# A change to a kernel

A Trainium2 kernel in raw Bass. Each change is traced through the code before it is run; then its result is given, and at the end why.

## The kernel

This version passes the check below. Parts that the changes do not touch are left out, as marked.

~~~python
import concourse.bass as bass
from concourse import mybir
from contextlib import ExitStack
F32, BF16, I32, U8 = mybir.dt.float32, mybir.dt.bfloat16, mybir.dt.int32, mybir.dt.uint8
ALU = mybir.AluOpType
ACT = mybir.ActivationFunctionType
AX = mybir.AxisListType
P = 128
NT = 16
BN = P * NT
GT = 8
ET = 8
HT = 4
D = 64
H = 128
DE = 32
EPS = 1e-5
# ... lines 18 to 23 stand in the diff
        self.nb = -(-nodes // BN) + 1
        self.nb += self.nb % 2
        self.tiles = self.nb * NT
        self.etiles = self.nb * ET
        assert self.etiles * P >= edges
        self.ix_columns = -(-self.etiles // IX) * IX
        self.rows = self.nb * BN
        assert nodes < self.rows - BN
        self.pad_node = (self.nb - 1) * BN
        self.wide = -(-(self.tiles + NT) // P) * P
def build(nc, z, a, out):
    ctx = ExitStack()
    NB = z.nb
    def sb(name, shape, dt=F32):
        return ctx.enter_context(nc.sbuf_tensor(name, shape, dt))
    def dram(name, shape, dt=F32):
        return nc.dram_tensor(name, shape, dt).ap()
    sets = [[ctx.enter_context(nc.semaphore(f"set{k}_{i}")) for i in range((78, 66)[k])] for k in range(2)]
    names, current = {}, [0]
    soft, base, first = {}, {}, [0]
# ... lines 44 to 46 left out
    def S(name):
        if name in POOL_DMAS:
            key = kept(name)
            if key not in soft:
                soft[key] = ctx.enter_context(nc.semaphore(key))
            return soft[key]
        if name not in names:
            names[name] = sets[current[0]][len(names)]
        return names[name]
# ... lines 56 to 63 left out
    def start_at_one(sp, semaphores):
        for s in semaphores:
            sp.sem_clear(s)
            sp.sem_inc(s, 1)
    def now(uses):
        return uses + (1 + first[0])
    def before(uses):
        return uses + first[0]
    def landed(name, uses, dmas=1):
        return uses * (16 * dmas) + (16 * dmas + since(name))
    s1_t, n1_t = dram("s1_t", [z.rows, H]), dram("n1_t", [z.rows, H])
    s2_t, n2_t = dram("s2_t", [z.rows, D]), dram("n2_t", [z.rows, D])
    x1_t, y1_t, y2_t = (dram(n, [z.rows, D]) for n in ("x1_t", "y1_t", "y2_t"))
# ... lines 77 to 97 stand in the diff
    w0 = sb("w0", [P, H])
    w1 = sb("w1", [P, 2 * H])
    w2 = sb("w2", [P, H])
    wg1, wg2, wi1, wi2 = (sb(n, [P, P]) for n in ("wg1", "wg2", "wi1", "wi2"))
    wm1 = sb("wm1", [P, H])
    wm1e = sb("wm1e", [P, H])
    wm2 = sb("wm2", [P, P])
    wu1, wu2 = sb("wu1", [P, H]), sb("wu2", [P, P])
    b0c, bg1c, bi1c, bm1c, bu1c = (sb(n, [P, 1]) for n in ("b0c", "bg1c", "bi1c", "bm1c", "bu1c"))
    b1r, b2r, bg2r, bi2r, bm2r, bu2r = (
        sb(n, [P, w]) for n, w in (("b1r", H), ("b2r", D), ("bg2r", D), ("bi2r", D), ("bm2r", D), ("bu2r", D)))
    ps_all = ctx.enter_context(nc.psum_tensor("ps_all", [P, 8 * 512], F32))
# ... lines 110 to 117 stand in the diff
    load_b = [work(f"load_b{u}", NT * D * 4) for u in range(2)]
    store_a = [work(f"store_a{u}", NT * H * 4) for u in range(2)]
    store_b = [work(f"store_b{u}", NT * H * 4) for u in range(2)]
# ... lines 121 to 124 left out
    bytes8 = [sb(f"bytes8_{u}", [P, HOT], U8) for u in range(2)]
# ... lines 126 to 128 left out
    def setup():
        pro = ExitStack()
        def tb(name, shape, dt=F32):
            return pro.enter_context(nc.sbuf_tensor(name, shape, dt))
# ... lines 133 to 135 left out
        def part(n, dt=I32):
            v = ring_i[:, used[0]:used[0] + n]
            used[0] += n
            assert used[0] <= RING_H
            return v if dt == I32 else v.bitcast(dt)
        src_i, dst_i, nxt_i = part(E), part(E), part(E)
        t_i, u_i, v_i = part(E), part(E), part(E)
        hi_f, lo_f, gt_f = part(E, F32), part(E, F32), part(E, F32)
# ... lines 144 to 161 stand in the diff
        NW = z.wide // P
        with nc.Block() as block:
            n_loads = [0]
            @block.sync
            def _(sp):
# ... lines 167 to 192 left out
                    load(b[0:D, :], col(n))
                    load(b[D:P, :], col(n))
                for b, n in ((b1r, "L0_gnn_b1"), (b2r, "L0_gnn_b2"), (bg2r, "L1_gnn_b2"), (bi2r, "L2_gnn_b2"),
# ... lines 196 to 220 stand in the diff
                pool.memset(tri[:, :], 1.0).then_inc(S("poolc"), 1)
                pool.wait_ge(S("poolc"), 1)
                pool.affine_select(out=tri[:, :], in_=tri[:, :], compare_op=ALU.is_gt, fill=0.0, base=0,
# ... lines 224 to 226 left out
                pool.affine_select(out=ident[:, :], in_=ident[:, :], compare_op=ALU.not_equal, fill=1.0, base=0,
                                   pattern=[[-1, P]], channel_multiplier=1).then_inc(S("poolc"), 1)
                pool.iota(iota_i[:, :], pattern=[[1, P]], base=0, channel_multiplier=0).then_inc(S("iotas"), 1)
# ... lines 230 to 236 stand in the diff
                        pool.wait_ge(S("winf"), c - 1)
                    for k, ix in enumerate((kw, kw2)):
                        pool.indirect_dma_start(
                            out=win_g[:, c % 2, k, :], out_offset=None, in_=a["dst_rows"],
                            in_offset=bass.IndirectOffsetOnAxis(ap=ix[:, c:c + 1], axis=0)).then_inc(S(f"wing{c % 2}"), 16)
            @block.vector
            def _(ve):
                k = [0]
                def step(ins):
                    k[0] += 1
                    ins.then_inc(S("chain"), 1)
                    ve.wait_ge(S("chain"), k[0])
                V = nc.vector
                for w in (wg1, wg2, wi1, wi2, wm1e, wm2, wu2):
                    last = V.memset(w[:, :], 0.0)
                last.then_inc(S("zeroed"), 1)
# ... lines 253 to 281 left out
                for s in range(steps):
                    if s >= 2:
                        ve.wait_ge(S("hist"), s - 1)
                    for d, v in enumerate((hi_f, lo_f)):
                        V.tensor_tensor(oh[:, s % 2, d, :, :],
                                        i32_f.unsqueeze(1).to_broadcast([P, CH, 32]),
                                        v[:, s * CH:(s + 1) * CH].unsqueeze(2).to_broadcast([P, CH, 32]),
                                        ALU.is_equal).then_inc(S("ohs"), 1)
                ve.wait_ge(S("hist"), steps)
                C, INC, EXC, ENDS, A, B, CC, DD = range(8)
                step(V.tensor_copy(sc[:, C, :], ps[0][0:32, 0:32]))
                step(V.tensor_tensor_scan(sc[:, INC, :], ones[0:32, :], sc[:, C, :], 0.0, ALU.mult, ALU.add))
                V.tensor_copy(sc[:, 10, 0:1], sc[:, INC, 31:32]).then_inc(S("tot"), 1)
                ve.wait_ge(S("rowp"), 1)
                step(V.tensor_copy(sc[:, 10, 1:2], ps[1][0:32, 0:1]))
                step(V.tensor_scalar(sc[:, ENDS, :], sc[:, INC, :], sc[:, 10, 1:2], None, ALU.add))
                step(V.tensor_tensor(sc[:, EXC, :], sc[:, ENDS, :], sc[:, C, :], ALU.subtract))
# ... lines 299 to 306 stand in the diff
                step(V.tensor_scalar(sc[:, CC, :], sc[:, DD, :], float(2 * ET - 2), None, ALU.is_gt))
                step(V.tensor_tensor(sc[:, B, :], sc[:, B, :], sc[:, CC, :], ALU.add))
                step(V.tensor_scalar(sc[:, CC, :], sc[:, DD, :], float(-ET), None, ALU.is_lt))
                step(V.tensor_tensor(sc[:, B, :], sc[:, B, :], sc[:, CC, :], ALU.add))
                step(V.tensor_scalar(sc[:, CC, :], sc[:, 11, :], float(z.tiles - NT), None, ALU.is_lt))
                step(V.tensor_tensor(sc[:, B, :], sc[:, B, :], sc[:, CC, :], ALU.mult))
                step(V.tensor_reduce(viol[0:32, 1:2], sc[:, B, :], AX.X, ALU.add))
                V.tensor_tensor(viol[:, 2:3], viol[:, 0:1], viol[:, 1:2], ALU.add).then_inc(S("viol"), 1)
# ... lines 315 to 336 stand in the diff
                for s in range(steps):
                    pe.wait_ge(S("ohs"), 2 * s + 2)
                    for k in range(CH):
                        last = pe.matmul(ps[0][0:32, 0:32], oh[:, s % 2, 0, k, :], oh[:, s % 2, 1, k, :],
                                         start=(s + k == 0), stop=(s == steps - 1 and k == CH - 1))
                    last.then_inc(S("hist"), 1)
                pe.wait_ge(S("tot"), 1)
                pe.wait_ge(S("poolc"), 4)
                pe.matmul(ps[1][0:32, 0:1], tri[:, :], sc[:, 10, 0:1], start=True, stop=True).then_inc(S("rowp"), 1)
                pe.wait_ge(S("viol"), 1)
                pe.matmul(ps[2][0:1, 0:1], viol[:, 2:3], ones[:, 0:1], start=True, stop=True).then_inc(S("violp"), 1)
                for c in range(NW):
# ... lines 349 to 355 stand in the diff
    g_rows, g_old = work("g_rows", H * 4), work("g_old", H * 4)
    g_new, g_same, g_low = work("g_new", H * 4), work("g_same", P * 4), work("g_low", P * 4)
    g_mask = sb("g_mask", [P, P])
    g_dst = sb("g_dst", [P, P], I32)
# ... lines 360 to 362 left out
    class General:
        def __init__(self, sums, width, table=None, direct=None):
            self.sums, self.width, self.table, self.direct = sums, width, table, direct
        def sync(self, sp):
            W = self.width
            sp.wait_ge(S("g_zero"), now(0))
            with sp.Fori(0, z.nb) as m:
                sp.dma_start(block_of(self.sums, m, W), store_a[0][:, 0:NT * W]).then_inc(S("g_cleared"), 16)
            def tile(m, t):
                k = m * ET + t
                sp.wait_ge(S("g_same"), before(k))
                sp.dma_start(g_dst[:, :], a["dst_rows"][bass.ds(k, 1), :].rearrange("o e -> (o e)").partition_broadcast(P)).then_inc(S("g_dst"), 16)
# ... lines 375 to 381 left out
        def gpsimd(self, pool):
            W = self.width
# ... lines 384 to 406 left out
        def vector(self, ve):
            W = self.width
# ... lines 409 to 415 left out
                def step(ins):
                    c[0] += 1
                    ins.then_inc(S("g_chain"), 1)
                    ve.wait_ge(S("g_chain"), before(k * 6 + c[0]))
# ... lines 420 to 434 left out
        def tensor(self, pe):
            W = self.width
# ... lines 437 to 458 left out
    def bodies(eng, body, by=2, behind=2):
# ... lines 460 to 465 left out
    def exists(m):
        return not isinstance(m, int) or m < NB
# ... lines 468 to 478 left out
    def gather_pool(pool, table, W, pitch, parts):
        def block(m, v, i, c):
            if v % 4 == 0:
                pool.wait_ge(S("ix"), landed("ix", c))
            if not isinstance(m, int) or m >= 2:
                pool.wait_ge(S(f"rows{v % 2}"), landed(f"rows{v % 2}", i - 1, ET))
            n = ET // len(parts)
            for k, summed in enumerate(parts):
# ... lines 487 to 489 left out
                for t in range(k * n, k * n + n):
                    at = v * ET + t
                    pool.indirect_dma_start(
                        out=slot_rows(at, W, pitch), out_offset=None, in_=table,
                        in_offset=bass.IndirectOffsetOnAxis(ap=ix_now[:, at:at + 1], axis=0)).then_inc(S(f"rows{v % 2}"), 16)
        for m in range(min(RB, NB)):
            block(m, m, m // 2, m // 4)
        n = max(NB - RB, 0) // RB
        if n:
            with pool.Fori(1, n + 1) as it:
                for v in range(RB):
# ... lines 501 to 532 stand in the diff
    def tiles3(ap, W=D):
        return ap.rearrange("p (j w) -> p j w", w=W)
    def per_node(table, m, q):
        return table[:, bass.ds(m * NT + q * GT, GT)].unsqueeze(2).to_broadcast([P, GT, D])
    def row(b, W=D, n=GT):
# ... lines 538 to 540 left out
    def norm_center(ve, m, pre, act_groups=()):
        V = nc.vector
        for q in range(2):
            ve.wait_ge(S(f"pre{q}"), now(m))
            V.tensor_reduce(stat[:, q, 0, :], tiles3(pre(q)), AX.X, ALU.add).then_inc(S(f"rs{q}"), 1)
        for q in range(2):
# ... lines 547 to 549 left out
            V.tensor_scalar(stat[:, q, 1, :], stat[:, q, 0, :], -1.0 / D, None, ALU.mult).then_inc(S(f"nm{q}"), 1)
# ... lines 551 to 555 left out
    def norm_square(act, m, q, pre, by_act=False, adds=False):
        A = nc.scalar
        if by_act:
            act.wait_ge(S(f"nm{q}"), now(m))
            for j in range(GT):
                last = A.activation(store_a[1][:, (NT + q * GT + j) * D:(NT + q * GT + j + 1) * D], pre(q)[:, j * D:(j + 1) * D], ACT.Square,
                                    bias=stat[:, q, 1, j:j + 1], accum_out=stat[:, q, 2, j:j + 1])
            last.then_inc(S(f"vs{q}"), 1)
        elif adds:
            act.wait_ge(S(f"xc{q}"), now(m))
            act.wait_ge(S(f"sd{q}"), before(m))
            for j in range(GT):
                last = A.activation(sq[q][:, j * D:(j + 1) * D], tmp[0][q][:, j * D:(j + 1) * D], ACT.Square,
# ... lines 569 to 578 left out
    def norm_apply(act, m, q, pre, to):
        act.wait_ge(S(f"shift{q}"), now(m))
        for j in range(GT):
            last = nc.scalar.activation(group(to, q)[:, j * D:(j + 1) * D], pre(q)[:, j * D:(j + 1) * D], ACT.Identity,
                                        bias=stat[:, q, 5, j:j + 1], scale=stat[:, q, 4, j:j + 1])
        last.then_inc(S(f"out{q}"), 1)
    def norm_var(ve, m, act_groups=()):
# ... lines 586 to 589 left out
    def norm_out(ve, m, to, act_groups=()):
        V = nc.vector
# ... lines 592 to 603 left out
    class Pass:
        ahead = 3
        double = True
        W = D
        pitch = D
# ... lines 609 to 625 left out
        def next_index(self, sp, m, i, v):
            if v % 4 == 2 and exists(m + 6):
                c = m // 4 if isinstance(m, int) else self.chunk
                for k in range(2):
                    name = f"{self.rows_signal}{k}"
                    sp.wait_ge(S(name), landed(name, i, self.rows_dmas))
                sp.wait_ge(S("ix"), landed("ix", c + 1, self.lists))
# ... lines 633 to 635 left out
        def sync_loop(self, sp, windows):
# ... lines 637 to 647 left out
            def next_inputs(m, u):
                if exists(m + 2):
                    for name in self.consumed:
                        sp.wait_ge(S(name), now(m))
                    self.load_block(sp, m + 2, u)
                    if not windows:
# ... lines 654 to 663 stand in the diff
                    self.sync_hot_first(sp, m, i, u)
                for table, buf, W, signals in self.stores:
                    for name in signals:
                        sp.wait_ge(S(name), now(m))
                    sp.dma_start(block_of(table, m, W), buf[u][:, 0:NT * W]).then_inc(S(f"put{u}"), 16)
# ... lines 669 to 687 left out
        def inputs_in(self, eng, i, u):
            eng.wait_ge(S(f"in{u}"), landed(f"in{u}", i, len(self.loads)))
        def stored(self, eng, i, u):
            eng.wait_ge(S(f"put{u}"), before(i * 16 * len(self.stores)))
        def sums_here(self, ve, m, i, u, q, windows):
            if windows:
                ve.wait_ge(S(f"agg{q}"), now(m))
# ... lines 695 to 702 stand in the diff
            return ps[q]
        def bank_free(self, pe, m, q):
            pe.wait_ge(S(f"mean{q}"), before(m))
        def collect(self, pe, m, i, u, q, places):
# ... lines 707 to 710 left out
            pe.wait_ge(S(f"hot{q}"), now(m))
            self.bank_free(pe, m, q)
            sums(pe, range(q * GT, q * GT + GT), lambda j, n: self.bank(u, q)[:, (j % GT) * D:(j % GT + n) * D],
                 D, self.hot_at(u), places).then_inc(S(f"agg{q}"), 1)
        def hot_at(self, u):
            return RING_D + u * HOT if self.double else RING_H
        hot_used = ("agg0", "agg1")
        from_kept = False
        tensor_behind = 2
        def hot(self, ve, m, u, q, windows):
            if windows and exists(m) and not self.from_kept:
# ... lines 722 to 728 stand in the diff
        def load_kept(self, sp, m, u):
            sp.dma_start(bytes8[u][:, :], kept_block(m)).then_inc(S(f"kept{u}"), 16)
        def load_kept_first(self, sp):
            for m in range(4):
                if m >= 2:
                    for q in range(2):
                        sp.wait_ge(S(f"hot{q}"), now(m - 2))
                self.load_kept(sp, m, m % 2)
        def load_kept_next(self, sp, m, u):
            if exists(m + 4):
                for q in range(2):
                    sp.wait_ge(S(f"hot{q}"), now(m + 2))
                self.load_kept(sp, m + 4, u)
        def widen_group(self, act, m, i, u, q, windows):
            if not windows or not exists(m):
                return
            act.wait_ge(S(f"kept{u}"), landed(f"kept{u}", i))
            if not isinstance(m, int) or m >= 2:
                act.wait_ge(S(self.hot_used[q]), before(m - 1))
            nc.scalar.activation(hot_matrices(self.hot_at(u), q), kept_matrices(u, q), ACT.Copy).then_inc(S(f"hot{q}"), 1)
# ... lines 749 to 811 left out
    def pair_transposes(pe, src, bank):
        for r in range(GT // 2):
            last = pe.transpose(bank[:, r * P:(r + 1) * P], src[:, r * P:(r + 1) * P], ident[:, :])
        return last
    def pair_products(pe, lhs, w, bank):
        for r in range(GT // 2):
            last = pe.matmul(bank[:, r * P:(r + 1) * P], lhs[:, r * P:(r + 1) * P], w[:, :], start=True, stop=True)
        return last
    class Sage2(Pass):
# ... lines 821 to 824 left out
            return ps[q + 6 * u]
        def bank_free(self, pe, m, q):
            if not isinstance(m, int) or m >= 2:
# ... lines 828 to 833 stand in the diff
        def load_kept_after(self, sp, back, m, u):
            for q in range(2):
                sp.wait_ge(S(f"hot{q}"), now(m - back))
# ... lines 837 to 842 left out
        def gather_in(self, ve, m, i, u, windows):
# ... lines 844 to 847 left out
            for q in range(2):
                agg = self.sums_here(ve, m, i, u, q, windows)
                ve.wait_ge(S(f"xc{q}"), before(m))
                V.tensor_tensor(tiles3(tmp[1][q][:, :]), tiles3(agg), per_node(invdeg, m, q), ALU.mult).then_inc(S(f"mean{q}"), 1)
# ... lines 852 to 966 left out
        def front(self, pe, m, i, u, windows, places=None):
# ... lines 968 to 984 left out
            self.front(pe, *later(m, i, u), windows, places)
    class Gcn2(Pass):
# ... lines 987 to 992 stand in the diff
            if not isinstance(m, int) or m >= 2:
                pe.wait_ge(S(f"mean{q}"), before(m - 1))
        def pre(self, u):
            return lambda q: (tmp[1], sq)[u][q][:, :]
        def take_block(self, ve, m, i, u, windows):
# ... lines 998 to 1005 left out
            for q in range(2):
                ve.wait_ge(S(f"mean{q}"), now(m))
                ve.wait_ge(S(f"out{q}"), before(m - 1) if exists_before(m) else before(0))
                V.tensor_tensor(tiles3(self.pre(u)(q)), tiles3(tmp[0][q][:, :]), per_node(dis, m, q), ALU.mult).then_inc(S(f"scaled{q}"), 1)
# ... lines 1010 to 1040 left out
                self.collect(pe, *later(m, i, u), 1, self.places(m + 1, 1))
            self.front(pe, *later(m, i, u), windows)
    class Gin(Pass):
# ... lines 1044 to 1049 stand in the diff
            self.inputs_in(ve, i, u)
            agg = self.sums_here(ve, m, i, u, q, windows)
            ve.wait_ge(S(f"tr{q}"), before(m))
            nc.vector.tensor_tensor(load_a[q][:, 0:GT * D], agg, group(load_b[u], q), ALU.add).then_inc(S(f"mean{q}"), 1)
        def vector(self, ve, m, i, u, windows):
# ... lines 1055 to 1057 left out
            for q in range(2):
                ve.wait_ge(S(f"mm{q}"), now(m))
                ve.wait_ge(S(f"out{q}"), before(m))
                V.tensor_tensor(tiles3(tmp[0][q][:, :]), tiles3(ps[6 + q]), row(bi2r), ALU.add).then_inc(S(f"sum{q}"), 1)
            for q in range(2):
                ve.wait_ge(S(f"last{q}"), now(m))
                V.scalar_tensor_tensor(tmp[1][q][:, :], group(load_b[u], q), 2.0, tmp[1][q][:, :], ALU.mult, ALU.add).then_inc(S(f"pre{q}"), 1)
# ... lines 1065 to 1123 left out
    CT = 4
    def tile_transposes(pe, src, bank):
        for r in range(CT):
            last = pe.transpose(bank[:, r * P:(r + 1) * P], src[:, r * P:(r + 1) * P], ident[:, :])
        return last
    def tile_products(pe, lhs, w, bank):
        for r in range(CT):
            last = pe.matmul(bank[:, r * P:(r + 1) * P], lhs[:, r * P:(r + 1) * P], w, start=True, stop=True)
        return last
    class Chunks(Pass):
# ... lines 1134 to 1140 stand in the diff
            if c == 0:
                self.rows_in(pe, i, u)
            if c % 2 == 0:
                pe.wait_ge(S(f"hot{c // 2}"), now(m))
            pe.wait_ge(S(f"mean{c}"), before(m))
            W = self.pitch
            sums(pe, range(c * CT, c * CT + CT), lambda j, n: ps[c][:, (j % CT) * W:(j % CT + n) * W],
                 W, self.hot_at(u), places).then_inc(S(f"agg{c}"), 1)
# ... lines 1149 to 1151 left out
        def tensor_loop(self, pe, windows):
# ... lines 1153 to 1156 left out
            bodies(pe, lambda m, i, u: self.tensor(pe, m, i, u, windows), by=TURN if windows else 2, behind=self.tensor_behind)
    class Sage0(Chunks):
        pitch = D + 1
        ahead = 2
# ... lines 1161 to 1166 stand in the diff
            if not exists(m):
                return
            V = nc.vector
            for c in (2 * q, 2 * q + 1):
                cols = lambda t: t[:, bass.ds(m * NT + c * CT, CT)]
                if windows:
                    ve.wait_ge(S(f"agg{c}"), now(m))
                    agg = tiles3(ps[c][:, 0:CT * (D + 1)], D + 1)
                    V.tensor_scalar(cols(deg).unsqueeze(2), agg[:, :, D:D + 1], 0.0, None, ALU.add).then_inc(S(f"deg{q}"), 1)
                    ve.wait_ge(S(f"deg{q}"), before(m * 2 + (c % 2 + 1)))
                    agg = agg[:, :, 0:D]
                else:
                    ve.wait_ge(S(f"sums{u}"), landed(f"sums{u}", i))
                    agg = tiles3(general_sums(u, D)[:, c * CT * D:(c + 1) * CT * D])
                V.tensor_scalar(stat[:, q, 0, 0:CT], cols(deg), 1.0, None, ALU.max).then_inc(S(f"least{q}"), 1)
                ve.wait_ge(S(f"least{q}"), before(m * 2 + (c % 2 + 1)))
                V.reciprocal(cols(invdeg), stat[:, q, 0, 0:CT]).then_inc(S(f"inv{q}"), 1)
                ve.wait_ge(S(f"inv{q}"), before(m * 2 + (c % 2 + 1)))
                ve.wait_ge(S(f"tr{c}"), before(m))
                V.tensor_tensor(tiles3(load_b[q][:, (c % 2) * CT * P:(c % 2 + 1) * CT * P], P)[:, :, D:P], agg,
                                cols(invdeg).unsqueeze(2).to_broadcast([P, CT, D]), ALU.mult).then_inc(S(f"mean{c}"), 1)
        def vector_loop(self, ve, windows):
# ... lines 1189 to 1195 stand in the diff
            V = nc.vector
            def own(c):
                ve.wait_ge(S(f"nmm{c}"), now(m))
                V.tensor_tensor(tiles3(store_a[u][:, c * 512:(c + 1) * 512], H), tiles3(ps[7], H), row(b1r, H, CT), ALU.add).then_inc(S(f"s1{c}"), 1)
# ... lines 1200 to 1208 left out
        def hot(self, ve, m, u, q, windows):
# ... lines 1210 to 1212 left out
        def narrow(self, act, m, i, u, q):
            act.wait_ge(S(f"hot{q}"), now(m))
            act.wait_ge(S(f"stow{u}"), before(i * 16))
            nc.scalar.activation(kept_matrices(u, q), hot_matrices(self.hot_at(u), q), ACT.Copy).then_inc(S(f"narrow{q}"), 1)
# ... lines 1217 to 1225 left out
        def scalar(self, act, m, i, u, windows):
            A = nc.scalar
# ... lines 1228 to 1294 left out
    class Sage1(Chunks):
        W = H
# ... lines 1297 to 1302 stand in the diff
        def take(self, ve, m, i, u, q, windows):
            if not exists(m):
                return
            self.inputs_in(ve, i, u)
            for c in (2 * q, 2 * q + 1):
# ... lines 1308 to 1310 left out
                else:
                    ve.wait_ge(S(f"sums{u}"), landed(f"sums{u}", i))
                    agg = general_sums(u, H)[:, c * 512:(c + 1) * 512]
                ve.wait_ge(S(f"tr{c}"), before(m))
                for r in range(CT):
                    last = nc.vector.scalar_tensor_tensor(
# ... lines 1317 to 1319 left out
                last.then_inc(S(f"mean{c}"), 1)
# ... lines 1321 to 1329 left out
        def scalar(self, act, m, i, u, windows):
            A = nc.scalar
# ... lines 1332 to 1363 left out
    class Messages(Pass):
        def emit(self):
            other = next_pass(self.number)
            gathered = store_a
            with nc.Block() as block:
# ... lines 1369 to 1402 left out
                def _(pool):
                    def general():
                        def body(m, v, c):
                            if v % 4 == 0:
                                pool.wait_ge(S("ix"), landed("ix", c, 2))
                            for h in range(2):
                                pool.wait_ge(S(f"tr{h}"), before(m))
                                gate(pool)
                                for t in range(HT):
                                    for k, ix in enumerate((ix_now, ix_dst)):
                                        to, at = t * P + k * D, v * ET + h * HT + t
# ... lines 1414 to 1468 left out
    class Update(Pass):
# ... lines 1470 to 1474 left out
        def pairs(self, u, h):
# ... lines 1476 to 1509 left out
        def gpsimd_windows(self, pool):
            def block(m, v, i, c):
# ... lines 1512 to 1519 left out
                for h in range(2):
                    for t in range(HT):
                        for k, ix in enumerate((ix_now, ix_dst)):
                            to, at = t * P + k * D, v * ET + h * HT + t
# ... lines 1524 to 1624 left out
        def turn(self, pe, kind, c, m, i, u, windows):
            n, s = self.use(kind, c, m), c % 2
            if kind == "m":
                pe.wait_ge(S(f"pair{u}"), landed(f"pair{u}", i + 1, 2 * ET))
                source = self.pairs(u, c)
            else:
                pe.wait_ge(S(f"mean{c // 2}"), now(m))
                pe.wait_ge(S(f"own{c // 2}"), now(m))
                source = load_a[c // 2][:, s * 512:(s + 1) * 512]
            self.wait_former(pe, "ev", kind, c, m, windows)
            tile_transposes(pe, source, ps[2 + s]).then_inc(S(f"{kind}tr{s}"), 1)
        def hidden(self, pe, kind, c, m, i, u, windows):
# ... lines 1637 to 1639 left out
            if kind == "m":
                pe.wait_ge(S(f"edges{u}"), landed(f"edges{u}", i + 1))
# ... lines 1642 to 1644 left out
                pe.matmul(ps[4 + s], wu1[:, :], tp[s][:, :], start=True, stop=True).then_inc(S(f"uhid{s}"), 1)
        def products(self, pe, kind, c, m, windows):
            n, s = self.use(kind, c, m), c % 2
# ... lines 1648 to 1661 stand in the diff
                 D, self.hot_at(u), places).then_inc(S(f"agg{q}"), 1)
        def tensor_loop(self, pe, windows):
            if windows:
# ... lines 1665 to 1674 left out
        def tensor(self, pe, m, i, u, windows):
            both = windows and exists(m + 2)
# ... lines 1677 to 1725 left out
                V.tensor_scalar(dis[:, :], above, 2.0, None, ALU.mult).then_inc(S("dis"), 1)
# ... lines 1727 to 1753 left out
                            nc.vector.tensor_scalar(deg[:, bass.ds(m * NT, NT)], tiles3(general_sums(0, D))[:, :, 0], 0.0, None, ALU.add).then_inc(S("deg"), 1)
# ... lines 1755 to 1764 left out
        Sage1(4, n1_t, General(sums2_t, H, table=n1_t)).emit()
        Sage2(5, n2_t, General(sums_t, D, table=n2_t)).emit()
        Gcn1(6, y1_t, General(sums_t, D, table=y1_t)).emit()
        Gcn2(7, y2_t, General(sums_t, D, table=y2_t)).emit()
        Gin(8, x2_t, General(sums_t, D, table=x2_t)).emit()
        Messages(9, x3_t, None).emit()
        Update(10, None, General(sums_t, D, direct=msg_t)).emit()
# ... lines 1772 to 1807 left out
~~~

## The check

Each version is built for the chip and then run in the instruction-level simulator with its race detector on. The run must end, and the outputs must be finite and agree with the reference within bounds. A version can fail by a data race, a semaphore race, a deadlock, NaN or inf, wrong values, a read of memory that it has not written, or a refusal by the build. The simulator fills memory that was never written with NaN and refuses most reads of bytes that still belong to an earlier tile.

## Change 1, to the kernel above

~~~diff
--- before.py
+++ after.py
@@ -18,6 +18,8 @@
 RB = 8
 RING = RB * ET
 IX = 4 * ET
+SKEWS = 4
+STEP = P // SKEWS
 class Sizes:
     def __init__(self, nodes, edges):
         self.nodes, self.edges = nodes, edges
@@ -77,21 +79,22 @@
     x2_t, x3_t = dram("x2_t", [z.rows, D]), dram("x3_t", [z.rows, D])
     msg_t = dram("msg_t", [z.etiles * P, D])
     sums_t, sums2_t = dram("sums_t", [z.rows, D]), dram("sums2_t", [z.rows, H])
-    hot_d = dram("hot_d", [z.nb * P, 2 * GT * NT * P // GT], U8)
+    hot_d = dram("hot_d", [z.nb * P, NT * P], U8)
     win_d = dram("win_d", [z.wide], I32)
-    slot_d = dram("slot_d", [2, z.wide], I32)
-    pref_d = dram("pref_d", [3, 32 * 32], I32)
+    slot_d = dram("slot_d", [3, z.wide], I32)
+    skew_d = dram("skew_d", [z.wide], I32)
+    pref_d = dram("pref_d", [5, 32 * 32], I32)
     def block_of(table, m, width):
         return table[bass.ds(m * BN, BN), :].rearrange("(p j) f -> p (j f)", p=P)
     src_ix = sb("src_ix", [P, z.ix_columns], I32)
     dst_ix = sb("dst_ix", [P, z.ix_columns], I32)
     dst_f = sb("dst_f", [P, z.etiles])
-    window = sb("window", [P, 2, z.wide])
-    slots = sb("slots", [1, 2, z.tiles], I32)
+    window = sb("window", [P, 3, z.wide])
+    slots = sb("slots", [1, 3, z.tiles], I32)
     flag = sb("flag", [1, 4], I32)
     deg = sb("deg", [P, z.tiles])
     invdeg = sb("invdeg", [P, z.tiles])
-    dis = sb("dis", [P, z.tiles])
+    dis = deg
     ident = sb("ident", [P, P])
     iota = sb("iota", [P, P])
     eps_c = sb("eps_c", [P, 1])
@@ -110,8 +113,8 @@
     ps = [ps_all[:, 512 * i:512 * (i + 1)] for i in range(8)]
     def work(name, bytes_):
         return sb(name, [P, bytes_ // 4])
-    HOT = 2 * 2 * GT * P
-    RING_D, RING_H = RING * (D + 1), RING * H
+    HOT = NT * P
+    RING_D, RING_H = SKEWS * RING * (D + 1), RING * H
     arena = sb("arena", [P, RING_D + 2 * HOT])
     ring = arena[:, 0:RING_H]
     load_a = [work(f"load_a{u}", NT * H * 4) for u in range(2)]
@@ -144,18 +147,21 @@
         i32_i = part(32)
         i32_f = part(32, F32)
         CH = 8
-        oh = tb("oh", [P, 2, 2, CH, 32], BF16)
+        oh = part(2 * CH * 32, BF16).rearrange("p (a b c d) -> p a b c d", a=2, b=2, c=CH)
         tri = tb("tri", [32, 32])
         ones = tb("ones", [P, 32])
-        sc = tb("sc", [32, 12, 32])
-        sc_i = tb("sc_i", [32, 6, 32], I32)
+        sc = part(12 * 32, F32)[0:32, :].rearrange("p (k n) -> p k n", k=12)
+        sc_i = part(8 * 32)[0:32, :].rearrange("p (k n) -> p k n", k=8)
         viol = tb("viol", [P, 4])
         kw = tb("kw", [P, z.wide // P], I32)
         kw2 = tb("kw2", [P, z.wide // P], I32)
         tid = tb("tid", [P, z.wide // P])
-        win_g = tb("win_g", [P, 2, 2, P], I32)
-        win_f = tb("win_f", [P, 2, 2, P])
-        iota_i = tb("iota_i", [P, P], I32)
+        skew = tb("skew", [P, z.wide // P], I32)
+        skew_f = tb("skew_f", [P, z.wide // P])
+        win_g = part(4 * P).rearrange("p (c k e) -> p c k e", c=2, k=2)
+        win_f = part(6 * P, F32).rearrange("p (c k e) -> p c k e", c=2, k=3)
+        upper, apart = part(P, F32), part(P, F32)
+        iota_i = part(P)
         tid_i = tb("tid_i", [P, z.wide // P], I32)
         zero_i = tb("zero_i", [1, 2 * NT], I32)
         steps = E // CH
@@ -196,25 +202,28 @@
                              (bm2r, "L3_gnn_mb2"), (bu2r, "L3_gnn_ub2")):
                     load(b[:, :], a[n].partition_broadcast(P))
                 sp.wait_ge(S("pref"), 1)
+                for k in range(5):
+                    sp.dma_start(pref_d[k, :].rearrange("(a b) -> a b", a=32), sc_i[:, 3 + k, :]).then_inc(S("tabs"), 16)
+                sp.wait_ge(S("tabs"), 80)
+                NR = z.tiles - NT
+                for table, k in ((win_d, 0), (skew_d, 4)):
+                    sp.dma_start(table[NT:z.tiles], pref_d[k, 0:NR]).then_inc(S("tabs2"), 16)
+                    sp.dma_start(table[0:NT].rearrange("(o n) -> o n", o=1), zero_i[:, 0:NT]).then_inc(S("tabs2"), 16)
                 for k in range(3):
-                    sp.dma_start(pref_d[k, :].rearrange("(a b) -> a b", a=32), sc_i[:, 3 + k, :]).then_inc(S("tabs"), 16)
-                sp.wait_ge(S("tabs"), 48)
-                NR = z.tiles - NT
-                sp.dma_start(win_d[NT:z.tiles], pref_d[0, 0:NR]).then_inc(S("tabs2"), 16)
-                sp.dma_start(win_d[0:NT].rearrange("(o n) -> o n", o=1), zero_i[:, 0:NT]).then_inc(S("tabs2"), 16)
-                for k in range(2):
                     sp.dma_start(slot_d[k, NT:z.tiles], pref_d[1 + k, 0:NR]).then_inc(S("tabs2"), 16)
                     sp.dma_start(slot_d[k:k + 1, 0:NT], zero_i[:, 0:NT]).then_inc(S("tabs2"), 16)
                 left = z.wide - z.tiles
                 for at in range(0, left, NT):
                     n = min(NT, left - at)
-                    sp.dma_start(win_d[z.tiles + at:z.tiles + at + n].rearrange("(o n) -> o n", o=1), zero_i[:, 0:n]).then_inc(S("tabs2"), 16)
-                sp.wait_ge(S("tabs2"), 16 * (6 + len(range(0, left, NT))))
-                for k in range(2):
+                    for table in (win_d, skew_d):
+                        sp.dma_start(table[z.tiles + at:z.tiles + at + n].rearrange("(o n) -> o n", o=1), zero_i[:, 0:n]).then_inc(S("tabs2"), 16)
+                sp.wait_ge(S("tabs2"), 16 * (10 + 2 * len(range(0, left, NT))))
+                for k in range(3):
                     sp.dma_start(slots[:, k, :], slot_d[k:k + 1, 0:z.tiles]).then_inc(S("tabs3"), 16)
                 with nc.allow_non_contiguous_dma(reason="a table of a few hundred numbers, once"):
                     sp.dma_start(kw[:, :], win_d.rearrange("(c p) -> p c", p=P)).then_inc(S("tabs4"), 16)
-                sp.wait_ge(S("tabs3"), 32)
+                    sp.dma_start(skew[:, :], skew_d.rearrange("(c p) -> p c", p=P)).then_inc(S("tabs4"), 16)
+                sp.wait_ge(S("tabs3"), 48)
                 sp.wait_ge(S("weights"), 16 * n_loads[0])
             @block.gpsimd
             def _(pool):
@@ -230,7 +239,7 @@
                 pool.iota(i32_i, pattern=[[1, 32]], base=0, channel_multiplier=0).then_inc(S("iotas"), 1)
                 pool.iota(sc_i[:, 0, :], pattern=[[1, 32]], base=0, channel_multiplier=32).then_inc(S("iotas"), 1)
                 pool.iota(tid_i[:, :], pattern=[[P, NW]], base=0, channel_multiplier=1).then_inc(S("iotas"), 1)
-                pool.wait_ge(S("tabs4"), 16)
+                pool.wait_ge(S("tabs4"), 32)
                 pool.wait_ge(S("kw2"), 1)
                 for c in range(NW):
                     if c >= 2:
@@ -299,8 +308,13 @@
                 step(V.tensor_copy(sc_i[:, 1, :], sc[:, EXC, :]))
                 step(V.tensor_scalar(sc_i[:, 3, :], sc_i[:, 1, :], 7, None, ALU.logical_shift_right))
                 step(V.tensor_copy(sc[:, A, :], sc_i[:, 3, :]))
-                step(V.tensor_scalar(sc[:, B, :], sc[:, A, :], float(P), float(2 * P), ALU.mult, ALU.add))
+                step(V.tensor_scalar(sc_i[:, 2, :], sc_i[:, 1, :], 5, None, ALU.logical_shift_right))
+                step(V.tensor_copy(sc[:, 8, :], sc_i[:, 2, :]))
+                step(V.tensor_scalar(sc[:, B, :], sc[:, 8, :], float(STEP), float(P), ALU.mult, ALU.add))
                 step(V.tensor_tensor(sc[:, B, :], sc[:, ENDS, :], sc[:, B, :], ALU.is_gt))
+                step(V.tensor_scalar(sc_i[:, 2, :], sc_i[:, 2, :], SKEWS - 1, None, ALU.bitwise_and))
+                step(V.tensor_scalar(sc_i[:, 7, :], sc_i[:, 2, :], 5, None, ALU.logical_shift_left))
+                step(V.tensor_scalar(sc_i[:, 6, :], sc_i[:, 2, :], 6, None, ALU.logical_shift_left))
                 step(V.tensor_scalar(sc_i[:, 1, :], sc_i[:, 0, :], 4, 3, ALU.logical_shift_right, ALU.logical_shift_left))
                 step(V.tensor_copy(sc[:, CC, :], sc_i[:, 1, :]))
                 step(V.tensor_tensor(sc[:, DD, :], sc[:, A, :], sc[:, CC, :], ALU.subtract))
@@ -315,22 +329,28 @@
                 step(V.tensor_scalar(sc_i[:, 1, :], sc_i[:, 3, :], 1.0, None, ALU.add))
                 step(V.tensor_scalar(sc_i[:, 4, :], sc_i[:, 3, :], RING - 1, None, ALU.bitwise_and))
                 step(V.tensor_scalar(sc_i[:, 5, :], sc_i[:, 1, :], RING - 1, None, ALU.bitwise_and))
+                step(V.tensor_tensor(sc_i[:, 6, :], sc_i[:, 6, :], sc_i[:, 4, :], ALU.add))
                 step(V.tensor_scalar(sc[:, A, :], sc[:, A, :], float(z.etiles - 1), None, ALU.min))
                 V.tensor_copy(sc_i[:, 3, :], sc[:, A, :]).then_inc(S("pref"), 1)
                 ve.wait_ge(S("violp"), 1)
                 step(V.tensor_scalar(sc[0:1, CC, 0:1], ps[2][0:1, 0:1], 1.0, None, ALU.min))
                 step(V.tensor_copy(flag[0:1, 0:1], sc[0:1, CC, 0:1]))
-                ve.wait_ge(S("tabs4"), 16)
+                ve.wait_ge(S("tabs4"), 32)
                 V.tensor_scalar(kw2[:, :], kw[:, :], 1.0, None, ALU.add).then_inc(S("kw2"), 1)
+                step(V.tensor_copy(skew_f[:, :], skew[:, :]))
                 for c in range(NW):
                     ve.wait_ge(S(f"wing{c % 2}"), 32 * (c // 2 + 1))
                     if c >= 2:
                         ve.wait_ge(S("wint"), c - 1)
-                    V.tensor_scalar(win_f[:, c % 2, :, :], win_g[:, c % 2, :, :], tid[:, c:c + 1], None,
-                                    ALU.add).then_inc(S("winf"), 1)
+                    step(V.tensor_scalar(win_f[:, c % 2, 0:2, :], win_g[:, c % 2, :, :], tid[:, c:c + 1], None, ALU.add))
+                    step(V.tensor_scalar(upper, iota[:, :], skew_f[:, c:c + 1], None, ALU.is_ge))
+                    step(V.tensor_tensor(apart, win_f[:, c % 2, 0, :], win_f[:, c % 2, 1, :], ALU.subtract))
+                    step(V.tensor_tensor(apart, apart, upper, ALU.mult))
+                    step(V.tensor_tensor(win_f[:, c % 2, 2, :], apart, win_f[:, c % 2, 1, :], ALU.add))
+                    ve.sem_inc(S("winf"), 1)
                     ve.wait_ge(S("wint"), c + 1)
                     V.tensor_copy(window[:, :, c * P:(c + 1) * P],
-                                  ps[4 + c % 2][:, 0:2 * P].rearrange("p (k t) -> p k t", k=2)).then_inc(S("wins"), 1)
+                                  ps[4 + c % 2][:, 0:3 * P].rearrange("p (k t) -> p k t", k=3)).then_inc(S("wins"), 1)
                 ve.wait_ge(S("wins"), NW)
             @block.tensor
             def _(pe):
@@ -349,7 +369,7 @@
                     pe.wait_ge(S("winf"), c + 1)
                     if c >= 2:
                         pe.wait_ge(S("wins"), c - 1)
-                    for k in range(2):
+                    for k in range(3):
                         last = pe.transpose(ps[4 + c % 2][:, k * P:(k + 1) * P], win_f[:, c % 2, k, :], ident[:, :])
                     last.then_inc(S("wint"), 1)
         pro.close()
@@ -501,32 +521,43 @@
                     block(it * RB + v, v, it * (RB // 2) + v // 2, it * 2 + v // 4)
         for m in range((n + 1) * RB, NB):
             block(m, m % RB, m // 2, m // 4)
-    def hot_matrices(at, q):
-        return arena[:, at:at + HOT].rearrange("p (q k j n) -> p q k j n", q=2, k=2, j=GT)[:, q]
-    def one_hots(ve, m, q, at):
+    def hot_matrices(at, q, pairs=False):
+        if pairs:
+            return arena[:, at:at + 2 * HOT].rearrange("p (q k j n) -> p q k j n", q=2, k=2, j=GT)[:, q]
+        return arena[:, at:at + HOT].rearrange("p (q j n) -> p q j n", q=2, j=GT)[:, q]
+    def one_hots(ve, m, q, at, pairs=False):
         V = nc.vector
-        V.tensor_tensor(hot_matrices(at, q),
-                        iota[:, :].unsqueeze(1).unsqueeze(1).to_broadcast([P, 2, GT, P]),
-                        window[:, :, bass.ds(m * NT + q * GT, GT)].unsqueeze(3).to_broadcast([P, 2, GT, P]),
-                        ALU.is_equal).then_inc(S(f"hot{q}"), 1)
+        if pairs:
+            V.tensor_tensor(hot_matrices(at, q, True),
+                            iota[:, :].unsqueeze(1).unsqueeze(1).to_broadcast([P, 2, GT, P]),
+                            window[:, 0:2, bass.ds(m * NT + q * GT, GT)].unsqueeze(3).to_broadcast([P, 2, GT, P]),
+                            ALU.is_equal).then_inc(S(f"hot{q}"), 1)
+        else:
+            V.tensor_tensor(hot_matrices(at, q),
+                            iota[:, :].unsqueeze(1).to_broadcast([P, GT, P]),
+                            window[:, 2, bass.ds(m * NT + q * GT, GT)].unsqueeze(2).to_broadcast([P, GT, P]),
+                            ALU.is_equal).then_inc(S(f"hot{q}"), 1)
     def kept_matrices(u, q):
-        return bytes8[u][:, :].rearrange("p (q k j n) -> p q k j n", q=2, k=2, j=GT)[:, q]
+        return bytes8[u][:, :].rearrange("p (q j n) -> p q j n", q=2, j=GT)[:, q]
     def kept_block(m):
         return hot_d[bass.ds(m * P, P), :]
-    def places_of(m, tiles):
+    def places_of(m, tiles, pairs=False):
         return [nc.values_load_multi_w_load_instructions(
-            slots[0:1, k, bass.ds(m * NT + tiles[0], len(tiles))], engines=(mybir.EngineType.PE,), min_val=0, max_val=RING - 1,
-            skip_runtime_bounds_check_because="the table holds remainders by RING")[1] for k in range(2)]
+            slots[0:1, k, bass.ds(m * NT + tiles[0], len(tiles))], engines=(mybir.EngineType.PE,), min_val=0,
+            max_val=(RING if pairs else SKEWS * RING) - 1,
+            skip_runtime_bounds_check_because="the table holds remainders by RING, and which of the skewed rings")[1]
+            for k in ((0, 1) if pairs else (2,))]
     def sums(pe, tiles, out, W, at, places):
-        first = tiles[0]
+        first, n = tiles[0], len(places)
         def both(ap):
             return ap.rearrange("p (o w) -> p o w", o=1).to_broadcast([P, 2, W])
         for j in tiles:
-            for k in range(2):
-                rows = ring[:, bass.ds(places[k][j - first] * W, W)]
+            for k in range(n):
+                rows = arena[:, bass.ds(places[k][j - first] * W, W)]
                 wide = W == D and j % GT < GT - 1
-                last = pe.matmul(out(j, 2) if wide else out(j, 1), hot_matrices(at, j // GT)[:, k, j % GT, :],
-                                 both(rows) if wide else rows, start=(k == 0), stop=(k == 1))
+                hot = hot_matrices(at, j // GT, True)[:, k, j % GT, :] if n == 2 else hot_matrices(at, j // GT)[:, j % GT, :]
+                last = pe.matmul(out(j, 2) if wide else out(j, 1), hot,
+                                 both(rows) if wide else rows, start=(k == 0), stop=(k == n - 1))
         return last
     def group(ap, q, W=D):
         return ap[:, q * GT * W:(q + 1) * GT * W]
@@ -654,10 +685,18 @@
                         self.load_sums(sp, m + 2, u)
             for m in range(self.inputs_ahead):
                 next_inputs(m, m % 2)
+            if windows:
+                for m in range(2):
+                    self.skewed(sp, m, m // 2, m % 2)
             if windows and self.from_kept:
                 self.load_kept_last(sp)
+            if windows:
+                for m in range(2, self.skew_lead):
+                    self.skewed(sp, m, m // 2, m % 2)
             def body(m, i, u, v):
                 if windows:
+                    to = (u + self.skew_lead) % 2
+                    self.skewed(sp, m + self.skew_lead, i + (u + self.skew_lead - to) // 2, to)
                     self.sync_rows(sp, m, i, u, v)
                 next_inputs(m + self.inputs_ahead, (u + self.inputs_ahead) % 2)
                 if windows:
@@ -695,8 +734,29 @@
                 return self.bank(u, q)[:, 0:GT * D]
             ve.wait_ge(S(f"sums{u}"), landed(f"sums{u}", i))
             return group(general_sums(u, D), q)
+        two_windows = False
+        skew_lead = 2
+        SKEW_DMAS = 3 * (SKEWS - 1)
         def rows_in(self, pe, i, u):
-            pe.wait_ge(S(f"rows{u}"), landed(f"rows{u}", i, ET))
+            pe.wait_ge(S(f"skew{u}"), landed(f"skew{u}", i, self.SKEW_DMAS))
+        def rows_landed(self, sp, m, i, u):
+            sp.wait_ge(S(f"rows{u}"), landed(f"rows{u}", i, ET))
+        def skewed(self, sp, m, i, u):
+            if self.two_windows or not exists(m):
+                return
+            self.rows_landed(sp, m, i, u)
+            sp.sem_inc(S("copying"), 1)
+            if not isinstance(m, int) or m >= 2:
+                sp.wait_ge(S("agg0"), before(m - 1))
+            sp.sem_inc(S("copying"), 1)
+            W, at = self.pitch, (m % RB) * ET
+            last = (at + (RING - 1)) % RING
+            def ring_of(k, slot, n):
+                return bass.ds((slot + k * RING) * W, n * W)
+            for k in range(1, SKEWS):
+                low = k * STEP
+                for a, b, to, source, n in ((low, P, at, at, ET), (0, low, at, at + 1, ET - 1), (0, low, last, at, 1)):
+                    sp.dma_start(arena[a:b, ring_of(k, to, n)], arena[a:b, ring_of(0, source, n)]).then_inc(S(f"skew{u}"), 16)
         def places(self, m, q):
             return places_of(m, range(q * GT, q * GT + GT)) if exists(m) else None
         def bank(self, u, q):
@@ -722,7 +782,7 @@
                 back = 2 if self.double else 1
                 if not isinstance(m, int) or m >= back:
                     ve.wait_ge(S(self.hot_used[q]), before(m + (1 - back)))
-                one_hots(ve, m, q, self.hot_at(u))
+                one_hots(ve, m, q, self.hot_at(u), self.two_windows)
         def hots(self, ve, m, u, windows):
             for q in range(2):
                 self.hot(ve, m, u, q, windows)
@@ -828,6 +888,7 @@
                 pe.wait_ge(S(f"mean{q}"), before(m - 1))
         inputs_ahead = 1
         tensor_behind = 4
+        skew_lead = 4
         from_kept = True
         def load_kept_last(self, sp):
             self.load_kept_after(sp, 2, 4, 0)
@@ -987,6 +1048,7 @@
         loads = ((y2_t, load_a, D), (x1_t, load_b, D))
         stores = ((x2_t, store_a, D, ("out0", "out1")),)
         consumed = ("mean0", "mean1", "sum0", "sum1")
+        skew_lead = 3
         def bank(self, u, q):
             return ps[q + 6 * u]
         def bank_free(self, pe, m, q):
@@ -1044,6 +1106,7 @@
         loads = ((x2_t, load_b, D),)
         stores = ((x3_t, store_a, D, ("out0", "out1")),)
         consumed = ("pre0", "pre1")
+        skew_lead = 3
         def take(self, ve, m, i, u, q, windows):
             if not exists(m):
                 return
@@ -1134,7 +1197,7 @@
         parts = ("agg0", "agg1", "agg2", "agg3")
         hot_used = ("agg1", "agg3")
         def places(self, m, c):
-            return places_of(m, range(c * CT, c * CT + CT)) if exists(m) else None
+            return places_of(m, range(c * CT, c * CT + CT), self.two_windows) if exists(m) else None
         def collect_chunk(self, pe, m, i, u, c, places):
             if not exists(m):
                 return
@@ -1161,6 +1224,10 @@
         loads = (None,)
         stores = ((s1_t, store_a, H, ("s13",)), (n1_t, store_b, H, ("n13",)))
         consumed = ("hid3",)
+        def rows_landed(self, sp, m, i, u):
+            if isinstance(m, int) and m == 0:
+                sp.wait_ge(S("zeros"), before(3))
+            super().rows_landed(sp, m, i, u)
         def load_block(self, sp, m, u):
             sp.dma_start(load_a[u][0:D, :], a["x_cols"][:, bass.ds(m * BN, BN)]).then_inc(S(f"in{u}"), 16)
         def take(self, ve, m, i, u, q, windows):
@@ -1189,7 +1256,7 @@
             for q in range(2):
                 nc.vector.memset(load_b[q][:, :], 0.0).then_inc(S("zeros"), 1)
             if windows:
-                nc.vector.memset(tiles3(ring[:, 0:RING * (D + 1)], D + 1)[:, :, D:D + 1], 1.0).then_inc(S("zeros"), 1)
+                nc.vector.memset(tiles3(arena[:, 0:RING_D], D + 1)[:, :, D:D + 1], 1.0).then_inc(S("zeros"), 1)
             ve.wait_ge(S("zeros"), before(3 if windows else 2))
             super().vector_loop(ve, windows)
         def vector(self, ve, m, i, u, windows):
@@ -1297,6 +1364,9 @@
         pitch = H
         ahead = 2
         double = False
+        two_windows = True
+        def rows_in(self, pe, i, u):
+            pe.wait_ge(S(f"rows{u}"), landed(f"rows{u}", i, ET))
         loads = ((s1_t, load_a, H),)
         stores = ((s2_t, store_a, D, ("s23",)), (n2_t, store_b, D, ("n23",)))
         consumed = ("mean3",)
@@ -1648,14 +1718,14 @@
             pe.wait_ge(S(f"{kind}rel{s}"), now(n))
             self.wait_former(pe, "sum", kind, c, m, windows)
             tile_products(pe, tq[s], (wm2 if kind == "m" else wu2)[:, :], ps[6 + s]).then_inc(S(f"{kind}mm{s}"), 1)
-        def rows_in(self, pe, m):
+        def rows_landed(self, sp, m, i, u):
             for h in range(2):
-                pe.wait_ge(S(f"msum{h}"), now(m))
+                sp.wait_ge(S(f"msum{h}"), now(m))
         def collect(self, pe, m, i, u, q, places):
             if not exists(m):
                 return
             if q == 0:
-                self.rows_in(pe, m)
+                self.rows_in(pe, i, u)
             pe.wait_ge(S(f"hot{q}"), now(m))
             pe.wait_ge(S(f"mean{q}"), before(m))
             sums(pe, range(q * GT, q * GT + GT), lambda j, n: ps[q][:, (j % GT) * D:(j % GT + n) * D],
~~~

### Trace

1. Hunks in order.
- Constants: `SKEWS = 4`, `STEP = 32`.
- Tables: `hot_d` narrows to `NT*P`, `window` and `slots` get a third row, `skew_d` is new, `pref_d` has 5 rows, `dis = deg`.
- Arena: `HOT` is 2048 words, `RING_D` is 4·64·65 = 16640.
- Setup: `oh`, `sc`, `sc_i`, `win_g`, `win_f`, `iota_i` move into `part(...)`; `skew`, `skew_f`, `upper`, `apart` are new.
- SP setup: five `pref_d` stores and more `tabs2`/`tabs3`/`tabs4` counts. Pool waits `tabs4` 32.
- Vector: skew rows, a stricter violation test, a blended window. PE makes three transposes.
- `hot_matrices`, `one_hots`, `places_of`, `sums`: one matrix per tile, or pairs for Sage1.
- `sync_loop`: `skewed` before and in the body. `Pass` gets `skewed`, `rows_landed`; `rows_in` waits `skew{u}`.
- Sage2, Gcn2 and Gin leads are 4, 3, 3. Sage0 waits `zeros` and widens its memset. Sage1 keeps `rows`. Update moves the `msum` wait to SP.

2. Setup counts. `tabs`: 5 DMAs give 80, as awaited. `tabs2`: two tables times two DMAs plus three slots times two is 10, plus 2 per leftover piece; the wait says `16 * (10 + 2 * len(...))`. `tabs3`: 3 DMAs, 48. `tabs4`: `kw` and `skew`, 32 on both Pool and Vector. All agree.

3. Which row goes where? `pref_d[k]` holds `sc_i[3+k]`: tile A, slot A, slot A+1, skewed slot, skew partition. `win_d` takes row 0, `skew_d` row 4, and `slot_d` rows 1 to 3. For EXC = 200: A = 1, `EXC >> 5` = 6, low bits 2, row 7 = 64, row 6 = 128 + 1 = 129. The in-place row 2 is masked only after `sc[:, 8, :]` copied it. Each of these is a `step`, so every read follows a semaphore, which the Trainium skill calls often required even on one engine.

4. Blend: `upper` is 1 where the edge partition is at least the skew, and the result is (w0 − w1)·upper + w1. Partitions 64 to 127 take tile A and 0 to 63 take tile A+1. `ve.sem_inc(S("winf"), 1)` stands alone, but the preceding `step` already waited for the last write to complete. PE's count c+1 holds. Reuse of `win_f` is covered by `wint` c−1, of `win_g` by `winf` c−1. Three transposes fill 384 of a bank's 512 columns.

5. Moved scratch: `oh` needs 2·2·8·32 = 1024 bf16, which is 512 words. The moved and new parts add 512+384+256+512+768+256+128 = 2816 words of the 8192 asserted. E is not printed, so the rest is not summed. The arena's next users sit in later blocks.

6. Does a skewed slot hold the right rows? For m = 0, k = 1: partitions 32..127 of slots 0..7 from slots 0..7; partitions 0..31 of slots 0..6 from slots 1..7; partitions 0..31 of slot 63 from slot 0. For m = 1, `at` = 8 and `last` = 7, so slot 7 is completed. For m = 8, `at` = 0 and `last` = 63 completes block 7. Each source belongs to the same block, already awaited.

7. Is an incomplete slot ever used? Tables are shifted by NT, so node block m has base tile (m−1)·8. The test refuses A − base above `2 * ET - 2` = 14, so the highest A is tile 6 of edge block m. PE's `rows_in` waits `skew{u}` for m. Tile 7, whose low part comes with block m+1, is not read by node block m. This also closes a race between the `last` copy and PE.

8. Overwriting: the copy of block m replaces block m−8, whose last reader is node block m−6. `sp.wait_ge(S("agg0"), before(m - 1))` guarantees agg0 through block m−2. PE matmuls complete in program order by the Trainium skill, so earlier sums are done.

9. Semaphore `skew{u}`: nine DMAs, 144 per block. Could blocks m−2 and m both be in flight? The agg0 wait for m covers m−2, and agg0 of m−2 itself waited on the whole skew count of m−2. The increments cannot mix. `copying` is counted, but no printed line waits on it.

10. Ring 0: Pool's reuse waits stand in left-out lines 487 to 489. If they wait on sums, as the `parts` names suggest, the copies precede those sums through `skew{u}`.

11. Deadlock, Sage2, lead 4. Blocks 0 and 1 are copied before `load_kept_last`, which waits hot(2), which needs agg(0): available. Skewed(2), (3) wait agg0(0), (1). Body 0: skewed(4) waits agg0(2), needing mean0(0) by `before(m - 1)`; input 0 was loaded by `inputs_ahead = 1`. Body m likewise needs mean0(m), whose input was issued in body m−1. The printed waits show no cycle. Lead 2 at body m waits agg0(m), whose copy was issued at body m−2.

12. Update, lead 2: skewed(m+2) waits msum(m+2), and that work waits `edges{u}` at i+1. Is that load issued before body m? The loading lines are left out, so this remains the main ordering risk. Nothing printed places the load after the wait.

13. End of loops: a dynamic m always passes `exists`, but `next_index` already tests `exists(m + 6)` in this loop, so its peeled tail plausibly exceeds lead 4. Parity: u = 1, lead 3 gives `to` = 0 and i + 2, correct for m + 3.

14. Sage0: pitch 65, so copies carry the ones column. The memset covers all 16640 words' column D, and `rows_landed` at m = 0 waits `zeros` before(3) before any copy. Gathers write the other columns.

15. Bounds: place 255 ends at 256·65 = 16640, exactly the hot base. Sage1 uses 64·128 = 8192, then pairs of 2·HOT = 4096 up to 12288, inside 20736. Kept bytes, `narrow` and `widen_group` all view 2·8·128. `sums` with one place has start and stop both true; a wide write into tile j+1 is overwritten by that tile's own start, in order.

16. `dis = deg`: the printed line writes `dis` from `above`. Sage0 reads `deg` earlier. Whether `deg` is needed afterwards lies in left-out lines.

17. Space: the arena grows from 12352 to 20736 words, +33536 bytes. `bytes8` returns 4096, `dis` its own width, and several setup buffers go. Table widths are not printed, so the total cannot be formed. Three more semaphore names must fit the fixed sets, whose use is not printed either. `m % RB` on a loop value rests on the builder.

18. Forecast: no printed line shows a fault. The riskiest access is the `last` copy beside running sums, closed by the limit of 14 and the agg0 wait. What remains is hidden: Update's edge loads, space, semaphore count and `deg` reuse. A pass is expected.

Verdict before the run: it passes the check (chance of passing: 66 in 100).

### Result

The version deadlocked.

~~~text
DeadlockException: Deadlock detected!
simulate(): machine quiescent with 5 timeline(s) still parked — deadlock:
  The program has branches, so an instruction said to be still to come may never run.
  Core 0: PE is stuck at I-16005 (EventSemaphore, just before kernel.py:559): set1_23 (Sem201) is 1 and must be >= 145. SP I-13056 (DMACopy, kernel.py:759) would add 16, but comes 5 instructions after I-13050, where SP is stuck; 51 more instructions would add to it.
  Core 0: ACT is stuck at I-15402 (EventSemaphore, just before kernel.py:599): set1_34 (Sem212) is 1 and must be >= 2. SP I-18024 (ISA, kernel.py:68) would add 1, but comes 349 instructions after I-13050, where SP is stuck; 21 more instructions would add to it.
  Core 0: PL is stuck at I-13976 (EventSemaphore, just before kernel.py:512): set1_25 (Sem203) is 1 and must be >= 2. PE I-16061 (Matmult, kernel.py:559) would add 1, but comes 16 instructions after I-16005, where PE is stuck; 16 more instructions would add to it.
  Core 0: DVE is stuck at I-14802 (EventSemaphore, just before kernel.py:912): set1_25 (Sem203) is 1 and must be >= 2. PE I-16061 (Matmult, kernel.py:559) would add 1, but comes 16 instructions after I-16005, where PE is stuck; 16 more instructions would add to it.
  Core 0: SP is stuck at I-13050 (EventSemaphore, just before kernel.py:646): set1_9 (Sem187) is 1 and must be >= 2. DVE I-14812 (TensorScalarPtr, kernel.py:918) would add 1, but comes 6 instructions after I-14802, where DVE is stuck; 25 more instructions would add to it.
~~~

## Trying a fix

The parked program is likely `Sage2`: by line count, kernel.py:912 is its `mean` product. PE waits for 145 on set1_23, which is 1 + 9 * 16, the first `skew{u}` total. SP would supply it from kernel.py:759, but is stuck earlier on set1_9 >= 2, `now(0)` of a `consumed` name in `next_inputs(0, 0)`. DVE adds that six instructions after its own wait for set1_25, likely `agg0` of block 0, which PE adds only after the skew wait. So the `inputs_ahead` loop blocks the copies its own wait needs. Step 11 missed that `next_inputs(0)` waits on block 0. The fault is the place of the new `range(2)` loop. Those two calls need only rows already gathered, so they can precede `next_inputs`; the load's wait must stay.

~~~diff
--- before.py
+++ after.py
@@ -684,9 +684,9 @@
                     if not windows:
                         self.load_sums(sp, m + 2, u)
+            if windows:
+                for m in range(2):
+                    self.skewed(sp, m, m // 2, m % 2)
             for m in range(self.inputs_ahead):
                 next_inputs(m, m % 2)
-            if windows:
-                for m in range(2):
-                    self.skewed(sp, m, m // 2, m % 2)
             if windows and self.from_kept:
                 self.load_kept_last(sp)
~~~

Blocks 0 and 1 are now copied before SP waits for any sums, so `agg0` and `agg1` of block 0 can finish, and `next_inputs(0)` can then load input 2. No count and no space changes. Passes with `inputs_ahead` of 0 keep their order. The remaining risk is a later wait that this stop hid: `Sage2` with lead 4, or `Update`, whose edge loads stand in left-out lines. A pass is somewhat more likely than not. Chance of passing: 66 in 100.

The patched version passed the check.

The run confirms the cure: with the two calls ahead of `next_inputs`, the program ends and the values agree, though the patched version was not run on a chip. The patch reorders SP's prologue and adds no wait, and `skewed` and the load's wait on `consumed` both stay, so nothing of the change is given up. Placing `Sage2` and its signal names rests partly on left-out lines. The feared later faults in `Sage2` and `Update` did not show.

## Why change 1 failed

A wait stops all that follows it in one program, so it must not depend on anything that those later instructions alone can enable; the rule comes from the code. Before the change `rows_in` waited on Pool's gathers, which SP's early wait did not hold up. The Trainium skill's page Debugging Trainium Hangs counts unsatisfiable semaphore waits among the causes of hangs, so a chip would hang too (not run).

The trace in hindsight. Step 11 went wrong. It began with "Blocks 0 and 1 are copied before `load_kept_last`" and never looked at the loop above them, whose context lines show `for m in range(self.inputs_ahead):` first. It then said "input 0 was loaded by `inputs_ahead = 1`". That was assumed: with `exists(m + 2)` and `self.load_block(sp, m + 2, u)`, the call `next_inputs(0, 0)` loads block 2.

The same step's "whose input was issued in body m−1" is wrong too: body m−1 calls `next_inputs` for m and so loads block m+2. Block m from 3 on comes from body m−3, and block 2 from the prologue; the loads of blocks 0 and 1 stand in left-out lines. The word "available" for agg(0) was false as well, because those sums wait on copies that stood behind the stuck wait.

Listing SP's prologue in order and asking what raises `consumed` at `now(0)` would have pointed to the fault. Sage2's own `consumed` names are not printed, so "The printed waits show no cycle" passed over a wait that it could not clear, and step 18's "no printed line shows a fault" rests on the same omission.

Step 12 suspected the Update order and step 18 listed it; the patched version keeps that order and passed, so it was no fault there.

To carry over. When a change makes an engine issue work that another engine must await, list that engine's prologue and loop in order. Check that no wait ahead of that work depends, directly or through other engines, on what that work alone enables, for each subclass setting such as `inputs_ahead`.
